# A change to a kernel

A Trainium2 kernel in Tile. Each change is traced through the code before it is run; then its result is given, and at the end why.

## The inputs

From the reference program:

~~~python
kernel_name = 'mk_conv_attn_hybrid_d2_conv_nchw256_2a61af'
~~~

The reference program's inputs, by name, type and shape:

~~~text
x: float32 [8, 256, 32, 32]
L0_conv_norm1_w: float32 [256]
L0_conv_norm1_b: float32 [256]
L0_conv_norm2_w: float32 [256]
L0_conv_norm2_b: float32 [256]
L0_conv_gamma1: float32 [256, 1, 1]
L0_conv_gamma2: float32 [256, 1, 1]
L0_conv_qkv_w: float32 [512, 256]
L0_conv_qkv_g: float32 [512]
L0_conv_qkv_b: float32 [512]
L0_conv_qkv_m: float32 [512]
L0_conv_qkv_v: float32 [512]
L0_conv_pe_w: float32 [256, 1, 3, 3]
L0_conv_pe_g: float32 [256]
L0_conv_pe_b: float32 [256]
L0_conv_pe_m: float32 [256]
L0_conv_pe_v: float32 [256]
L0_conv_proj_w: float32 [256, 256]
L0_conv_proj_g: float32 [256]
L0_conv_proj_b: float32 [256]
L0_conv_proj_m: float32 [256]
L0_conv_proj_v: float32 [256]
L0_conv_pi_w: float32 [1024, 256]
L0_conv_dw_w: float32 [1024, 1, 3, 3]
L0_conv_fft_p: float32 [256, 1, 1, 8, 5]
L0_conv_po_w: float32 [256, 512]
L1_attn_WQ: float32 [256, 256]
L1_attn_WK: float32 [256, 256]
L1_attn_WV: float32 [256, 256]
L1_ffn_Wr: float32 [256, 8]
L1_ffn_br: float32 [8]
L1_ffn_W1: float32 [8, 256, 256]
L1_ffn_b1: float32 [8, 256]
L1_ffn_g1: float32 [8, 256]
L1_ffn_be1: float32 [8, 256]
L1_ffn_m1: float32 [8, 256]
L1_ffn_v1: float32 [8, 256]
L1_ffn_W2: float32 [8, 256, 256]
L1_ffn_b2: float32 [8, 256]
L1_ffn_g2: float32 [8, 256]
L1_ffn_be2: float32 [8, 256]
L1_ffn_m2: float32 [8, 256]
L1_ffn_v2: float32 [8, 256]
L1_ffn_Wo: float32 [8, 256, 256]
L1_ffn_bo: float32 [8, 256]
~~~

## The kernel

This version passes the check below. Parts that the changes do not touch are left out, as marked.

~~~python
import math
from contextlib import ExitStack
import concourse.bass as bass
import concourse.tile as tile
from concourse import mybir
from concourse.masks import make_identity
from concourse._compat import with_exitstack
F32 = mybir.dt.float32
F32R = mybir.dt.float32r
BF16 = mybir.dt.bfloat16
AF = mybir.ActivationFunctionType
ALU = mybir.AluOpType
AX = mybir.AxisListType
PSUM = bass.MemoryType.PSUM
DRAM = bass.MemoryType.DRAM
P = 128
B, C, H, W = 8, 256, 32, 32
N = H * W
HALF = 512
KC = C // P
NH, KD, HD = 4, 32, 64
HID = 2 * C
NE = 8
PS = 8
NT = N // P
QC = 256
BAND = PS * W
BN_EPS = 1e-5
RMS_EPS = 1e-6
LN_EPS = 1e-5
A_EPS = 1e-9
MOE_EPS = 1e-3
_VEC = [
    ("n1w", 2), ("n1b", 2), ("n2w", 2), ("n2b", 2), ("gam1", 2), ("gam2", 2),
    ("qkv_g", 4), ("qkv_b", 4), ("qkv_m", 4), ("qkv_v", 4),
    ("pe_g", 2), ("pe_b", 2), ("pe_m", 2), ("pe_v", 2),
    ("proj_g", 2), ("proj_b", 2), ("proj_m", 2), ("proj_v", 2),
    ("pe_w", 18), ("dw_w", 72),
    ("b1", 16), ("g1", 16), ("be1", 16), ("m1", 16), ("v1", 16),
    ("b2", 16), ("g2", 16), ("be2", 16), ("m2", 16), ("v2", 16),
    ("bo", 16),
]
_VOFF = {}
_n = 0
for _name, _w in _VEC:
# ... lines 46 to 51 stand in the diff
    tc: tile.TileContext,
    x: bass.AP,
    vecs: bass.AP,
    qkv_wT: bass.AP,
    proj_wT: bass.AP,
    pi_wT: bass.AP,
    po_wT: bass.AP,
    fft_pT: bass.AP,
    wqT: bass.AP,
    wkT: bass.AP,
    wvT: bass.AP,
    wr: bass.AP,
    br: bass.AP,
    w1: bass.AP,
    w2: bass.AP,
    wo: bass.AP,
    c_dft: bass.AP,
    c_idft: bass.AP,
    c_sel: bass.AP,
    out: bass.AP,
):
    nc = tc.nc
    xv = x.rearrange("b (k p) h w -> b p k (h w)", p=P)
    ov = out.rearrange("b (k p) h w -> b p k (h w)", p=P)
    const = ctx.enter_context(tc.tile_pool(name="const", bufs=1))
    dram = ctx.enter_context(tc.tile_pool(name="dram", bufs=1, space=DRAM))
    small = ctx.enter_context(tc.tile_pool(name="small", bufs=4))
    vec = const.tile([P, NVEC], F32, name="vec")
    nc.sync.dma_start(vec, vecs)
    def col(name, i=0, n=1):
        o, w = _VOFF[name]
        assert i + n <= w
        return vec[:, o + i : o + i + n]
    def cols(name):
        return col(name, 0, _VOFF[name][1])
    ident = const.tile([P, P], F32, name="ident")
    make_identity(nc, ident)
    mean_c = const.tile([P, P], F32, name="mean_c")
    nc.gpsimd.memset(mean_c, 1.0 / C)
    def const_col(val, name):
        c = const.tile([P, 1], F32, tag=name, name=name)
        nc.gpsimd.memset(c, val)
        return c
    eps_bn = const_col(BN_EPS, "eps_bn")
    eps_rms = const_col(RMS_EPS, "eps_rms")
    eps_ln = const_col(LN_EPS, "eps_ln")
    eps_moe = const_col(MOE_EPS, "eps_moe")
    def bn_fold(g, b, m, v, eps, name, extra=None):
        n = _VOFF[g][1]
        s = const.tile([P, n], F32, tag=f"{name}_s", name=f"{name}_s")
        o = const.tile([P, n], F32, tag=f"{name}_o", name=f"{name}_o")
        nc.scalar.activation(s, cols(v), AF.Sqrt, bias=eps)
        nc.vector.reciprocal(s, s)
        nc.vector.tensor_mul(s, s, cols(g))
        if extra is None:
            nc.vector.tensor_mul(o, cols(m), s)
            nc.vector.tensor_sub(o, cols(b), o)
        else:
            nc.vector.tensor_sub(o, cols(extra), cols(m))
            nc.vector.tensor_mul(o, o, s)
            nc.vector.tensor_add(o, o, cols(b))
        return s, o
    def transpose_rows(p, width, pT, q0, ps_t):
        nj = width // P
        for j0 in range(0, nj, 4):
            jn = min(4, nj - j0)
            tp = ps_t.tile([P, 4, P], F32, tag="tp", name="tp")
# ... lines 119 to 124 stand in the diff
        wpool = l0.enter_context(tc.tile_pool(name="w0", bufs=1))
        one = l0.enter_context(tc.tile_pool(name="one0", bufs=1))
        two = l0.enter_context(tc.tile_pool(name="two0", bufs=2))
        ps_s = l0.enter_context(tc.tile_pool(name="ps_s0", bufs=2, space=PSUM))
        ps_o = l0.enter_context(tc.tile_pool(name="ps_o0", bufs=1, space=PSUM))
        ps_m = l0.enter_context(tc.tile_pool(name="ps_m0", bufs=2, space=PSUM))
        def load_x(b):
            t[b] = two.tile([P, KC, N], F32, tag="t", name="t", bufs=3)
            nc.sync.dma_start(t[b], xv[b])
        load_x(0)
        qkvw = wpool.tile([P, KC, 2 * C], F32, name="qkvw")
        nc.sync.dma_start(qkvw, qkv_wT.rearrange("(k p) o -> p k o", p=P))
        projw = wpool.tile([P, KC, C], F32, name="projw")
        nc.sync.dma_start(projw, proj_wT.rearrange("(k p) o -> p k o", p=P))
        piw = wpool.tile([P, KC, 2 * HID], F32, name="piw")
        nc.sync.dma_start(piw, pi_wT.rearrange("(k p) o -> p k o", p=P))
        pow_ = wpool.tile([P, HID // P, C], F32, name="pow_")
        nc.sync.dma_start(pow_, po_wT.rearrange("(k p) o -> p k o", p=P))
        dft = wpool.tile([P, P], F32, name="dft")
        nc.sync.dma_start(dft, c_dft)
        idft = wpool.tile([P, P], F32, name="idft")
        nc.sync.dma_start(idft, c_idft)
        load_x(1)
        nf = PS * (PS // 2 + 1)
        filt = wpool.tile([P, 2, C], F32, name="filt")
        with tc.tile_pool(name="fset", bufs=1) as fset:
            sel = fset.tile([nf, P], F32, name="sel")
            nc.sync.dma_start(sel, c_sel)
            fp = fset.tile([nf, C], F32, name="fp")
            nc.sync.dma_start(fp, fft_pT)
            fps = ps_m.tile([P, HALF], F32, tag="mm", name="fps")
# ... lines 156 to 168 stand in the diff
        nc.gpsimd.memset(pick, 0.0)
        nc.gpsimd.affine_select(
            out=pick, in_=pick, compare_op=ALU.not_equal, fill=1.0, base=0,
            pattern=[[-1, NH], [0, P]], channel_multiplier=1,
        )
        nc.gpsimd.tensor_copy(pick_m, pick)
        pickr = one.tile([P, NH, HD], F32, tag="full", name="pickr")
        nc.gpsimd.memset(pickr, 0.0)
        for half in range(2):
            nc.gpsimd.affine_select(
                out=pickr, in_=pickr, compare_op=ALU.not_equal, fill=1.0, base=-(4 + 4 * half),
# ... lines 180 to 190 stand in the diff
            return p
        vpad = [padded(f"vpad{i}") for i in range(KC)]
        hpad = [padded(f"hpad{i}") for i in range(2)]
# ... lines 194 to 404 stand in the diff
        nc.sync.dma_start(t[b], t_d[b])
    zpool = ctx.enter_context(tc.tile_pool(name="z", bufs=1))
    wm = ctx.enter_context(tc.tile_pool(name="wm", bufs=1))
    z = [zpool.tile([P, KC, N], F32, tag=f"z{b}", name=f"z{b}") for b in range(B)]
    wrs = wm.tile([P, KC, NE], F32, name="wrs")
    nc.sync.dma_start(wrs, wr.rearrange("(k p) e -> p k e", p=P))
    brs = wm.tile([1, NE], F32, name="brs")
    nc.sync.dma_start(brs, br)
    ones1 = wm.tile([1, P], F32, name="ones1")
    nc.gpsimd.memset(ones1, 1.0)
    wT = wm.tile([NE, N], F32, name="wT")
    def layer_norm(b, work, ps_m):
        for h in range(2):
            hs = slice(h * HALF, (h + 1) * HALF)
            mu = ps_m.tile([P, HALF], F32, tag="mm", name="mu")
            for k in range(KC):
                nc.tensor.matmul(mu, mean_c, t[b][:, k, hs], start=(k == 0), stop=(k == KC - 1))
            sq = work.tile([P, KC, HALF], F32, tag="sq", name="sq")
            for k in range(KC):
                nc.vector.tensor_sub(z[b][:, k, hs], t[b][:, k, hs], mu)
                nc.gpsimd.tensor_mul(sq[:, k, :], z[b][:, k, hs], z[b][:, k, hs])
            var = ps_m.tile([P, HALF], F32, tag="mm", name="var")
            for k in range(KC):
                nc.tensor.matmul(var, mean_c, sq[:, k, :], start=(k == 0), stop=(k == KC - 1))
            r = work.tile([P, HALF], F32, tag="r", name="r")
            nc.scalar.activation(r, var, AF.Sqrt, bias=eps_ln)
            nc.vector.reciprocal(r, r)
            for k in range(KC):
                nc.vector.tensor_mul(z[b][:, k, hs], z[b][:, k, hs], r)
    with ExitStack() as l1:
        wpool = l1.enter_context(tc.tile_pool(name="w1", bufs=1))
        one = l1.enter_context(tc.tile_pool(name="one1", bufs=1))
        two = l1.enter_context(tc.tile_pool(name="two1", bufs=2))
        ps_s = l1.enter_context(tc.tile_pool(name="ps_s1", bufs=2, space=PSUM))
        ps_t = l1.enter_context(tc.tile_pool(name="ps_t1", bufs=2, space=PSUM))
        ps_m = l1.enter_context(tc.tile_pool(name="ps_m1", bufs=2, space=PSUM))
        ws = []
        for nm_, src in (("wq", wqT), ("wk", wkT), ("wv", wvT)):
            w_ = wpool.tile([P, KC, C], F32, tag=nm_, name=nm_)
            nc.sync.dma_start(w_, src.rearrange("(k p) o -> p k o", p=P))
            ws.append(w_)
        wq_s, wk_s, wv_s = ws
        feat = wpool.tile([P, KC, N], F32, name="feat")
        def causal_attention(b):
            layer_norm(b, one, ps_m)
            q = one.tile([P, KC, N], F32, tag="q", name="q")
            kk = one.tile([P, KC, N], F32, tag="k", name="kk")
            for g in range(KC):
                for h in range(2):
                    hs = slice(h * HALF, (h + 1) * HALF)
                    for w_, dst, sc in ((wq_s, q, 1.0 / math.sqrt(C)), (wk_s, kk, 1.0)):
                        pq = ps_m.tile([P, HALF], F32, tag="mm", name="pq1")
                        for k in range(KC):
                            nc.tensor.matmul(
                                pq, w_[:, k, g * P : (g + 1) * P], z[b][:, k, hs], start=(k == 0), stop=(k == KC - 1)
                            )
                        nc.scalar.activation(dst[:, g, hs], pq, AF.Copy, scale=sc)
            v = one.tile([P, NT, C], F32, tag="v", name="v")
            for j in range(0, NT, 2):
                pv = ps_m.tile([P, 2, C], F32, tag="mm", name="pv")
                for i in range(2):
                    js = slice((j + i) * P, (j + i + 1) * P)
                    for k in range(KC):
                        nc.tensor.matmul(pv[:, i, :], z[b][:, k, js], wv_s[:, k, :], start=(k == 0), stop=(k == KC - 1))
                nc.vector.tensor_copy(v[:, j : j + 2, :], pv)
            for qc in range(N // QC):
                nq = QC // P
                pT = one.tile([P, NT, QC], F32, tag="pT", name="pT1")
                for qt in range(nq):
                    i = qc * nq + qt
                    q0 = i * P
                    width = q0 + P
                    s = ps_s.tile([P, N], F32, tag="s", name="s1")
                    for h in range(2):
                        hs = slice(h * HALF, (h + 1) * HALF)
                        for k in range(KC):
                            nc.tensor.matmul(
                                s[:, hs], q[:, k, q0 : q0 + P], kk[:, k, hs], start=(k == 0), stop=(k == KC - 1)
                            )
                    nm = small.tile([P, 1], F32, tag="nm", name="nm1")
                    nc.vector.tensor_reduce(nm, s, AX.X, ALU.max, negate=True)
                    pr = two.tile([P, N], F32, tag="pr", name="pr1")
                    nc.scalar.activation(pr[:, :width], s[:, :width], AF.Exp, bias=nm)
# ... lines 488 to 496 left out
                    sm = small.tile([P, 1], F32, tag="sm", name="sm1")
                    nc.vector.scalar_tensor_tensor(
                        pr[:, :width], s[:, :width], 0.0, pr[:, :width], ALU.not_equal, ALU.mult, accum_out=sm
                    )
                    rs = small.tile([P, 1], F32, tag="rs", name="rs1")
                    nc.vector.tensor_scalar_add(rs, sm, A_EPS)
                    nc.vector.reciprocal(rs, rs)
                    nc.gpsimd.tensor_scalar(pr[:, :width], pr[:, :width], rs, 1.0, ALU.mult, ALU.mult)
                    transpose_rows(pr, width, pT, qt * P, ps_t)
                po = ps_m.tile([P, KC, QC], F32, tag="mm", name="po1")
                nj = (qc + 1) * nq
                for g in range(KC):
                    for j in range(nj):
                        c0 = max(0, j * P - qc * QC)
                        nc.tensor.matmul(
                            po[:, g, c0:], v[:, j, g * P : (g + 1) * P], pT[:, j, c0:], start=(j == 0), stop=(j == nj - 1)
                        )
                tb = t[b][:, :, qc * QC : (qc + 1) * QC]
                nc.vector.tensor_add(tb, tb, po)
        for b in range(B):
            causal_attention(b)
            layer_norm(b, one, ps_m)
# ... lines 519 to 522 left out
        nc.vector.tensor_scalar_mul(feat, feat, 1.0 / B)
        pwT = ps_s.tile([NE, N], F32, tag="s", name="pwT")
        for i in range(NT):
            lg = ps_m.tile([P, NE], F32, tag="mm", name="lg")
# ... lines 527 to 529 left out
            nm = small.tile([P, 1], F32, tag="nm", name="nmg")
            nc.vector.tensor_reduce(nm, lg, AX.X, ALU.max, negate=True)
            ge = small.tile([P, NE], F32, tag="ge", name="ge")
            sm = small.tile([P, 1], F32, tag="sm", name="smg")
            nc.scalar.activation(ge, lg, AF.Exp, bias=nm, accum_out=sm)
            rs = small.tile([P, 1], F32, tag="rs", name="rsg")
            nc.vector.reciprocal(rs, sm)
            nc.vector.tensor_scalar_mul(ge, ge, rs)
            nc.tensor.transpose(pwT[:, i * P : (i + 1) * P], ge, ident)
        nc.vector.tensor_copy(wT, pwT)
    with ExitStack() as l2:
        wp = l2.enter_context(tc.tile_pool(name="we", bufs=2))
        hp = l2.enter_context(tc.tile_pool(name="hp", bufs=2))
        ps = l2.enter_context(tc.tile_pool(name="ps2", bufs=8, space=PSUM))
        s1, o1 = bn_fold("g1", "be1", "m1", "v1", eps_moe, "bn1", extra="b1")
        s2, o2 = bn_fold("g2", "be2", "m2", "v2", eps_moe, "bn2", extra="b2")
        sel8 = hp.tile([NE, NE, P], F32, name="sel8", bufs=1)
# ... lines 547 to 556 left out
        for e in range(NE):
            w1s = wp.tile([P, KC, C], F32, tag="w1s", name="w1s")
            nc.sync.dma_start(w1s, w1[e].rearrange("(k p) o -> p k o", p=P))
            w2s = wp.tile([P, KC, C], F32, tag="w2s", name="w2s")
            nc.sync.dma_start(w2s, w2[e].rearrange("(k p) o -> p k o", p=P))
            wos = wp.tile([P, KC, C], F32, tag="wos", name="wos")
            nc.sync.dma_start(wos, wo[e].rearrange("(k p) o -> p k o", p=P))
            wb = wp.tile([P, N], F32, tag="wb", name="wb")
            for h in range(2):
                hs = slice(h * HALF, (h + 1) * HALF)
                pw = ps.tile([P, HALF], F32, tag="mm", name="pw")
                nc.tensor.matmul(pw, sel8[:, e, :], wT[:, hs], start=True, stop=True)
                nc.scalar.copy(wb[:, hs], pw)
            for b in range(B):
                for h in range(2):
                    hs = slice(h * HALF, (h + 1) * HALF)
                    def layer(dst, w_, src, sc, bi):
                        for g in range(KC):
                            pm = ps.tile([P, HALF], F32, tag="mm", name="pm")
                            for k in range(KC):
                                nc.tensor.matmul(
                                    pm, w_[:, k, g * P : (g + 1) * P], src[:, k, :], start=(k == 0), stop=(k == KC - 1)
                                )
                            c = KC * e + g
                            nc.scalar.activation(
                                dst[:, g, :], pm, AF.Relu, bias=bi[:, c : c + 1], scale=sc[:, c : c + 1]
                            )
                    h1 = hp.tile([P, KC, HALF], F32, tag="h1", name="h1")
                    layer(h1, w1s, z[b][:, :, hs], s1, o1)
                    h2 = hp.tile([P, KC, HALF], F32, tag="h2", name="h2")
                    layer(h2, w2s, h1, s2, o2)
                    for g in range(KC):
                        py = ps.tile([P, HALF], F32, tag="mm", name="pye")
                        for k in range(KC):
                            nc.tensor.matmul(
                                py, wos[:, k, g * P : (g + 1) * P], h2[:, k, :], start=(k == 0), stop=(k == KC - 1)
                            )
                        y = hp.tile([P, HALF], F32, tag="y", name="y", bufs=3)
                        nc.vector.scalar_tensor_tensor(
                            y, py, col("bo", KC * e + g), wb[:, hs], ALU.add, ALU.mult
                        )
                        nc.gpsimd.tensor_add(t[b][:, g, hs], t[b][:, g, hs], y)
# ... lines 599 to 604 left out
def _dft_constants(np):
    ps, nv = PS, PS // 2 + 1
    yy, xx = np.meshgrid(np.arange(ps), np.arange(ps), indexing="ij")
    basis, sel = [], []
    for v in range(nv):
        for u in range(ps):
            edge = v in (0, ps // 2)
            if edge and u > ps // 2:
                continue
            alone = edge and u in (0, ps // 2)
            row = np.zeros((ps, nv))
            row[u, v] += 0.5 if edge else 1.0
            if edge:
                row[(-u) % ps, v] += 0.5
            phase = 2.0 * np.pi * (u * yy + v * xx) / ps
            norm = np.sqrt((1.0 if alone else 2.0) / (ps * ps))
            basis.append(norm * np.cos(phase))
            sel.append(row)
            if not alone:
                basis.append(norm * np.sin(phase))
                sel.append(row)
    n = ps * ps
    basis, sel = np.stack(basis), np.stack(sel).reshape(n, ps * nv)
    dft = np.zeros((ps, 2, ps, 2, n))
    for k in range(2):
        dft[:, k, :, k, :] = basis.transpose(1, 2, 0)
    dft = dft.reshape(2 * n, 2 * n)
    sel = np.concatenate([sel, sel]).T
    return [np.ascontiguousarray(a, dtype=np.float32) for a in (dft, dft.T, sel)]
def kernel(**inputs):
# ... lines 635 to 637 left out
    from concourse import mybir as _mybir
    from concourse.bass_utils import run_bass_kernel_spmd as _run
    i = {k: _np.asarray(v) for k, v in inputs.items()}
    l0, l1 = "L0_conv_", "L1_ffn_"
    perm = _np.arange(C + 2 * NH * KD).reshape(NH, 2 * KD + HD)
    perm = _np.concatenate(
        [perm[:, :KD].reshape(-1), perm[:, KD : 2 * KD].reshape(-1), perm[:, 2 * KD :].reshape(-1)]
# ... lines 645 to 649 left out
    v = {
        "n1w": groups(i[l0 + "norm1_w"]), "n1b": groups(i[l0 + "norm1_b"]),
        "n2w": groups(i[l0 + "norm2_w"]), "n2b": groups(i[l0 + "norm2_b"]),
        "gam1": groups(i[l0 + "gamma1"]), "gam2": groups(i[l0 + "gamma2"]),
        "pe_w": taps(i[l0 + "pe_w"]), "dw_w": taps(i[l0 + "dw_w"]), "bo": groups(i[l1 + "bo"]),
# ... lines 655 to 662 left out
    dft, idft, sel = _dft_constants(_np)
    given = {
        "x": i["x"],
        "vecs": _np.concatenate([v[name] for name, _ in _VEC], axis=1),
# ... lines 667 to 670 left out
        "fft_pT": i[l0 + "fft_p"].reshape(C, -1).T,
# ... lines 672 to 679 left out
        "c_dft": dft,
        "c_idft": idft,
# ... lines 682 to 684 left out
    arrays, args = {}, []
    for name in _ARRAYS:
        a = _np.ascontiguousarray(given[name])
        arrays[f"in_{name}_dram"] = a
        args.append(nc.dram_tensor(f"in_{name}_dram", a.shape, _mybir.dt.from_np(a.dtype), kind="ExternalInput").ap())
    args.append(nc.dram_tensor("out_0_dram", (B, C, H, W), F32, kind="ExternalOutput").ap())
    with _tile.TileContext(nc) as tc:
        conv_attn_hybrid_kernel(tc, *args)
    r = _run(nc, [arrays], core_ids=[0])
    return r.results[0]["out_0_dram"]
~~~

## The check

Each version is built for the chip and then run in the instruction-level simulator with its race detector on. The run must end, and the outputs must be finite and agree with the reference within bounds. A version can fail by a data race, a semaphore race, a deadlock, NaN or inf, wrong values, a read of memory that it has not written, or a refusal by the build. The simulator fills memory that was never written with NaN and refuses most reads of bytes that still belong to an earlier tile. Tile gives a tile its slot at its first write; tiles of one tag take their slots in the order in which the code first writes them, while other ready work may be reordered; a deadlock over slots is found when the kernel is built. The race detector takes semaphore waits and drains, with what follows from them, as order. Queue order serves between TensorE's matmuls and transposes, except in the row-tile case below; on another engine it does not order a compute instruction's write after an earlier compute instruction's read, whatever the distance. It also counts as data races, when nothing orders them, two engines on one PSUM bank and 32-partition quadrant, reads included; two matmuls from different row tiles of one tiling mode into one bank and quadrant; and two Pool instructions in which different Q7 cores both read or both write the same 16 partitions, the cores being counted from each operand's start partition. A wait on an engine's compute instruction covers its earlier compute instructions. Most reads of SBUF or PSUM bytes last written under another tensor's name are refused, padding included.

## Change 1, to the kernel above

~~~diff
--- before.py
+++ after.py
@@ -46,6 +46,14 @@
     _VOFF[_name] = (_n, _w)
     _n += _w
 NVEC = _n
+class InOrder:
+    def __init__(self, tc, engine):
+        self._tc, self._engine = tc, engine
+    def __getattr__(self, name):
+        method = getattr(self._engine, name)
+        def call(*args, **kwargs):
+            return self._tc.keep_in_program_order(method(*args, **kwargs))
+        return call
 @with_exitstack
 def conv_attn_hybrid_kernel(
     ctx: ExitStack,
@@ -119,6 +127,7 @@
             for j in range(jn):
                 nc.tensor.transpose(tp[:, j, :], p[:, (j0 + j) * P : (j0 + j + 1) * P], ident)
             nc.scalar.copy(pT[:, j0 : j0 + jn, q0 : q0 + P], tp[:, :jn, :])
+    pe, act, dve, pool = (InOrder(tc, e) for e in (nc.tensor, nc.scalar, nc.vector, nc.gpsimd))
     t_d = [dram.tile([P, KC, N], F32, tag=f"td{b}", name=f"td{b}") for b in range(B)]
     t = [None] * B
     with ExitStack() as l0:
@@ -156,13 +165,34 @@
             nc.tensor.matmul(fps[:, :C], sel, fp, start=True, stop=True)
             nc.vector.tensor_copy(filt[:, 0, :], fps[:, :C])
             nc.vector.tensor_copy(filt[:, 1, :], fps[:, :C])
+        def through(w, bname, n, name):
+            ps = ps_m.tile([P, HALF], F32, tag="mm", name="thr")
+            for g in range(n):
+                for k in range(KC):
+                    nc.tensor.matmul(
+                        ps[:, g : g + 1], w[:, k, g * P : (g + 1) * P], col(bname, k), start=(k == 0), stop=(k == KC - 1)
+                    )
+            r = const.tile([P, n], F32, tag=name, name=name)
+            nc.vector.tensor_copy(r, ps[:, :n])
+            return r
         qkv_s, qkv_o = bn_fold("qkv_g", "qkv_b", "qkv_m", "qkv_v", eps_bn, "qkv")
+        qkv_n = through(qkvw, "n1b", 4, "qkv_n")
+        nc.vector.tensor_mul(qkv_n, qkv_n, qkv_s)
+        nc.vector.tensor_add(qkv_o, qkv_o, qkv_n)
         nc.vector.tensor_scalar_mul(qkv_s[:, 0:1], qkv_s[:, 0:1], KD ** -0.5)
         nc.vector.tensor_scalar_mul(qkv_o[:, 0:1], qkv_o[:, 0:1], KD ** -0.5)
         pe_s, pe_o = bn_fold("pe_g", "pe_b", "pe_m", "pe_v", eps_bn, "pe")
+        pe_w = const.tile([P, KC, 9], F32, name="pe_w")
+        for g in range(KC):
+            nc.vector.tensor_scalar_mul(pe_w[:, g, :], col("pe_w", 9 * g, 9), pe_s[:, g : g + 1])
         proj_s, proj_o = bn_fold("proj_g", "proj_b", "proj_m", "proj_v", eps_bn, "proj")
         nc.vector.tensor_mul(proj_s, proj_s, cols("gam1"))
         nc.vector.tensor_mul(proj_o, proj_o, cols("gam1"))
+        ng = HID // P
+        pi_o = through(piw, "n2b", 2 * ng, "pi_o")
+        dw_w = cols("dw_w").rearrange("p (g k) -> p g k", k=9)
+        dw_o = const.tile([P, 2 * ng], F32, name="dw_o")
+        nc.vector.tensor_mul(dw_o, pi_o, dw_w[:, :, 4])
         pick_m = wpool.tile([P, NH, P], F32R, name="pick_m")
         pick_r = wpool.tile([P, NH // 2, P], F32R, name="pick_r")
         pick = one.tile([P, NH, P], F32, tag="full", name="pick")
@@ -180,11 +210,8 @@
                 pattern=[[-1, NH], [0, HD]], channel_multiplier=1,
             )
         nc.gpsimd.tensor_copy(pick_r.rearrange("p a (b c) -> p (a b) c", c=HD), pickr)
-        stat = []
-        for i in range(2):
-            st = wpool.tile([P, N], F32R, name=f"stat{i}")
-            nc.gpsimd.memset(st.bitcast(F32), 0.0)
-            stat.append(st)
+        stat = wpool.tile([P, N], F32R, name="stat")
+        nc.gpsimd.memset(stat.bitcast(F32), 0.0)
         def padded(name):
             p = one.tile([P, H + 2, W + 2], F32, tag=name, name=name)
             nc.gpsimd.memset(p, 0.0)
@@ -194,211 +221,316 @@
         def interior(p, h):
             r = H // 2
             return p[:, 1 + h * r : 1 + (h + 1) * r, 1 : 1 + W]
-        def dwconv(dst, p, wname, g):
-            d3 = dst.rearrange("p (h w) -> p h w", w=W)
-            for k in range(9):
-                src = p[:, k // 3 : k // 3 + H, k % 3 : k % 3 + W]
-                wk = col(wname, 9 * g + k)
-                if k == 0:
-                    nc.vector.tensor_scalar_mul(d3, src, wk)
-                else:
-                    nc.vector.scalar_tensor_tensor(d3, src, wk, d3, ALU.mult, ALU.add)
-        def rms_norm(b, wname, bname):
-            xn = one.tile([P, KC, N], F32, tag="xn", name="xn")
+        def rows(ap):
+            return ap.rearrange("p (h w) -> p h w", w=W)
+        def tap(dst, p, w, k):
+            src = p[:, k // 3 : k // 3 + H, k % 3 : k % 3 + W]
+            dve.scalar_tensor_tensor(rows(dst), src, w[:, k : k + 1], rows(dst), ALU.mult, ALU.add)
+        OTHERS = (0, 1, 2, 3, 5, 6, 7, 8)
+        def rms_norm(b, wname, xn):
             for h in range(2):
                 hs = slice(h * HALF, (h + 1) * HALF)
-                sq = two.tile([P, KC, HALF], F32, tag="sq", name="sq", bufs=1)
-                for k in range(KC):
-                    nc.gpsimd.tensor_mul(sq[:, k, :], t[b][:, k, hs], t[b][:, k, hs])
+                sq = one.tile([P, KC, HALF], F32, tag="full", name="sq")
+                act.activation(sq, t[b][:, :, hs], AF.Square)
                 ms = ps_m.tile([P, HALF], F32, tag="mm", name="ms")
                 for k in range(KC):
-                    nc.tensor.matmul(ms, mean_c, sq[:, k, :], start=(k == 0), stop=(k == KC - 1))
-                r = two.tile([P, HALF], F32, tag="r", name="r", bufs=1)
-                nc.scalar.activation(r, ms, AF.Sqrt, bias=eps_rms)
-                nc.vector.reciprocal(r, r)
+                    pe.matmul(ms, mean_c, sq[:, k, :], start=(k == 0), stop=(k == KC - 1))
+                r = two.tile([P, HALF], F32, tag="rs", name="r")
+                act.activation(r, ms, AF.Sqrt, bias=eps_rms)
+                yield 2.0
+                dve.reciprocal(r, r)
                 for k in range(KC):
-                    nc.vector.tensor_mul(xn[:, k, hs], t[b][:, k, hs], r)
-                    nc.scalar.activation(
-                        xn[:, k, hs], xn[:, k, hs], AF.Identity, bias=col(bname, k), scale=col(wname, k)
-                    )
-            return xn
+                    dve.scalar_tensor_tensor(xn[:, k, hs], t[b][:, k, hs], col(wname, k), r, ALU.mult, ALU.mult)
+                yield 3.0
         def conv1x1(ps, w, o0, src, hs):
             for k in range(KC):
-                nc.tensor.matmul(
+                pe.matmul(
                     ps, w[:, k, o0 : o0 + P], src[:, k, hs], start=(k == 0), stop=(k == KC - 1)
                 )
-        def attention(b):
-            xn = rms_norm(b, "n1w", "n1b")
-            qst = one.tile([P, NH, N], F32R, tag="qst", name="qst")
-            kst = one.tile([P, NH, N], F32R, tag="kst", name="kst")
-            o = one.tile([P, KC, N], F32, tag="o", name="o")
-            for g in range(4):
-                full = one.tile([P, N], F32, tag="full", name="full") if g < 2 else o[:, g - 2, :]
-                for h in range(2):
-                    hs = slice(h * HALF, (h + 1) * HALF)
-                    pq = ps_m.tile([P, HALF], F32, tag="mm", name="pq")
-                    conv1x1(pq, qkvw, g * P, xn, hs)
-                    dst = full[:, hs]
-                    nc.scalar.activation(
-                        dst, pq, AF.Identity, bias=qkv_o[:, g : g + 1], scale=qkv_s[:, g : g + 1]
-                    )
-                    if g >= 2:
-                        nc.gpsimd.tensor_copy(interior(vpad[g - 2], h), dst.rearrange("p (h w) -> p h w", w=W))
-                if g < 2:
-                    hi = one.tile([P, N], F32R, tag="hi", name="hi")
-                    nc.gpsimd.tensor_copy(hi, full)
-                    lo = one.tile([P, N], F32R, tag="lo", name="lo")
-                    nc.gpsimd.tensor_sub(lo, full, hi.bitcast(F32))
-                    for r in range(4):
-                        src, dst = ((hi, lo, hi, lo)[r], qst) if g == 0 else ((hi, hi, lo, lo)[r], kst)
-                        for hd in range(NH):
-                            nc.sync.dma_start(
-                                dst[r * KD : (r + 1) * KD, hd, :].bitcast(F32), src[hd * KD : (hd + 1) * KD, :].bitcast(F32)
-                            )
-            vT = one.tile([P, NT, C], F32, tag="vT", name="vT")
+        att = {}
+        hid_of = {}
+        xn2 = {}
+        def qkv_group(b, g, dst):
+            for h in range(2):
+                hs = slice(h * HALF, (h + 1) * HALF)
+                pq = ps_m.tile([P, HALF], F32, tag="mm", name="pq")
+                conv1x1(pq, qkvw, g * P, att[b]["xn"], hs)
+                act.activation(dst[:, hs], pq, AF.Identity, bias=qkv_o[:, g : g + 1], scale=qkv_s[:, g : g + 1])
+                yield 1.7
+        def queries_keys(b):
+            att[b] = {"xn": one.tile([P, KC, N], F32, tag="xn", name="xn")}
+            yield from rms_norm(b, "n1w", att[b]["xn"])
+            for g in range(2):
+                full = one.tile([P, N], F32, tag="full", name="full")
+                yield from qkv_group(b, g, full)
+                hi = one.tile([P, N], F32R, tag=f"hi{g}", name="hi")
+                pool.tensor_copy(hi, full)
+                lo = one.tile([P, N], F32R, tag=f"lo{g}", name="lo")
+                pool.tensor_sub(lo, full, hi.bitcast(F32))
+                att[b][g] = (hi, lo)
+        def stack(b):
+            for g in range(2):
+                hi, lo = att[b][g]
+                name = ("qst", "kst")[g]
+                att[b][name] = st = one.tile([P, NH, N], F32R, tag=name, name=name)
+                for r in range(4):
+                    src = (hi, lo, hi, lo)[r] if g == 0 else (hi, hi, lo, lo)[r]
+                    for hd in range(NH):
+                        nc.sync.dma_start(
+                            st[r * KD : (r + 1) * KD, hd, :].bitcast(F32), src[hd * KD : (hd + 1) * KD, :].bitcast(F32)
+                        )
+        def values(b):
+            vT = att[b]["vT"] = one.tile([P, NT, C], F32, tag="vT", name="vT")
             for g in range(KC):
+                full = one.tile([P, N], F32, tag="full", name="vfull")
+                yield from qkv_group(b, 2 + g, full)
+                pool.tensor_copy(vpad[g][:, 1 : 1 + H, 1 : 1 + W], rows(full))
                 for j0 in range(0, NT, 4):
                     tp = ps_m.tile([P, 4, P], F32, tag="mm", name="tpv")
                     for j in range(4):
-                        nc.tensor.transpose(tp[:, j, :], o[:, g, (j0 + j) * P : (j0 + j + 1) * P], ident)
-                    nc.vector.tensor_copy(vT[:, j0 : j0 + 4, g * P : (g + 1) * P], tp)
+                        pe.transpose(tp[:, j, :], full[:, (j0 + j) * P : (j0 + j + 1) * P], ident)
+                    act.copy(vT[:, j0 : j0 + 4, g * P : (g + 1) * P], tp)
+                    yield 0.5
+        def v_conv(b):
+            o = att[b]["o"] = one.tile([P, KC, N], F32, tag="o", name="o")
             for g in range(KC):
-                dwconv(o[:, g, :], vpad[g], "pe_w", g)
-                nc.scalar.activation(
-                    o[:, g, :], o[:, g, :], AF.Identity, bias=pe_o[:, g : g + 1], scale=pe_s[:, g : g + 1]
-                )
-            yield
-            st = stat[b % 2]
+                mid = vpad[g][:, 1 : 1 + H, 1 : 1 + W]
+                act.activation(rows(o[:, g, :]), mid, AF.Identity, bias=pe_o[:, g : g + 1], scale=pe_w[:, g, 4:5])
+            for g in range(KC):
+                for k in OTHERS:
+                    tap(o[:, g, :], vpad[g], pe_w[:, g, :], k)
+                    yield 1.3
+        def maxima(b):
+            qst, kst = att[b]["qst"], att[b]["kst"]
             nq = HALF // P
-            for half in range(2):
-                tq = ps_m.tile([P, 4, P], F32, tag="mm", name="tq")
-                for i in range(nq):
-                    qt = half * nq + i
-                    qs = slice(qt * P, (qt + 1) * P)
-                    sg = small.tile([P, 3, NH], F32, tag="sg", name="sg")
-                    sm = small.tile([P, NH], F32, tag="sm", name="sm")
-                    for hd in range(NH):
-                        s = ps_s.tile([P, N], F32, tag="s", name="sa")
-                        for h in range(2):
-                            hs = slice(h * HALF, (h + 1) * HALF)
-                            nc.tensor.matmul(s[:, hs], qst[:, hd, qs], kst[:, hd, hs], start=True, stop=True)
-                        nm = sg[:, 0, hd : hd + 1]
-                        nc.vector.tensor_reduce(nm.bitcast(F32R), s, AX.X, ALU.max, negate=True)
-                        junk = two.tile([P, N], BF16, tag="junk", name="junk")
-                        nc.scalar.activation(junk, s, AF.Exp, bias=nm, accum_out=sm[:, hd : hd + 1])
-                    nc.vector.reciprocal(sm, sm)
-                    nc.vector.tensor_copy(sg[:, 1, :].bitcast(F32R), sm)
-                    nc.vector.tensor_sub(sg[:, 2, :].bitcast(F32R), sm, sg[:, 1, :])
-                    nc.tensor.transpose(tq[: 3 * NH, i, :], sg.rearrange("p a b -> p (a b)"), ident)
-                    yield
-                nc.vector.tensor_copy(
-                    st[: 3 * NH, half * HALF : (half + 1) * HALF].rearrange("p (a b) -> p a b", b=P), tq[: 3 * NH]
-                )
-            for half in range(2):
-                qs = slice(half * HALF, (half + 1) * HALF)
-                po = [ps_o.tile([P, HALF], F32, tag=f"po{i}", name=f"po{i}") for i in range(NH // 2)]
-                for j in range(NT):
-                    ks = slice(j * P, (j + 1) * P)
-                    for pair in range(NH // 2):
-                        s = ps_s.tile([P, 2, HALF], F32, tag="s", name="sb")
-                        for i in range(2):
-                            hd = 2 * pair + i
-                            nc.tensor.matmul(s[:, i, :], kst[:, hd, ks], qst[:, hd, qs], start=True, stop=False)
-                            nc.tensor.matmul(s[:, i, :], pick_m[:, hd, :], st[:, qs], start=False, stop=True)
-                        pT = two.tile([P, 2, HALF], F32, tag="pT", name="pT", bufs=3)
-                        nc.scalar.activation(pT, s, AF.Exp)
-                        for i in range(2):
-                            hd = 2 * pair + i
-                            nc.tensor.matmul(
-                                po[pair][i * HD : (i + 1) * HD, :],
-                                vT[:, j, hd * HD : (hd + 1) * HD],
-                                pT[:, i, :],
-                                start=(j == 0),
-                                stop=(j == NT - 1),
-                            )
-                    if j % 2:
-                        yield
+            tq = {}
+            late = []
+            def sums(qt, sg, sm):
+                half, i = divmod(qt, nq)
+                if i == 0:
+                    tq[half] = ps_o.tile([P, 4, P], F32, tag="po0", name="tq")
+                dve.reciprocal(sm, sm)
+                dve.tensor_copy(sg[:, 1, :].bitcast(F32R), sm)
+                dve.tensor_sub(sg[:, 2, :].bitcast(F32R), sm, sg[:, 1, :])
+                pe.transpose(tq[half][: 3 * NH, i, :], sg.rearrange("p a b -> p (a b)"), ident)
+                if i == nq - 1:
+                    dve.tensor_copy(
+                        stat[: 3 * NH, half * HALF : (half + 1) * HALF].rearrange("p (a b) -> p a b", b=P),
+                        tq[half][: 3 * NH],
+                    )
+            for qt in range(NT):
+                qs = slice(qt * P, (qt + 1) * P)
+                sg = small.tile([P, 3, NH], F32, tag="sg", name="sg")
+                sm = small.tile([P, NH], F32, tag="sm", name="sm")
+                for hd in range(NH):
+                    s = ps_s.tile([P, N], F32, tag="s", name="sa")
+                    for h in range(2):
+                        hs = slice(h * HALF, (h + 1) * HALF)
+                        pe.matmul(s[:, hs], qst[:, hd, qs], kst[:, hd, hs], start=True, stop=True)
+                    nm = sg[:, 0, hd : hd + 1]
+                    dve.tensor_reduce(nm.bitcast(F32R), s, AX.X, ALU.max, negate=True)
+                    act.activation(s, s, AF.Exp, bias=nm, accum_out=sm[:, hd : hd + 1])
+                    if hd == 1 and late:
+                        sums(*late.pop())
+                    yield 1.35
+                late.append((qt, sg, sm))
+            sums(*late.pop())
+        def attend(b, half):
+            qst, kst, vT = (att[b][n] for n in ("qst", "kst", "vT"))
+            qs = slice(half * HALF, (half + 1) * HALF)
+            po = [ps_o.tile([P, HALF], F32, tag=f"po{i}", name=f"po{i}") for i in range(NH // 2)]
+            def product(j, pair, pT):
+                for i in range(2):
+                    hd = 2 * pair + i
+                    pe.matmul(
+                        po[pair][i * HD : (i + 1) * HD, :],
+                        vT[:, j, hd * HD : (hd + 1) * HD],
+                        pT[:, i, :],
+                        start=(j == 0),
+                        stop=(j == NT - 1),
+                    )
+            late = None
+            rss = []
+            for j in range(NT):
+                ks = slice(j * P, (j + 1) * P)
                 for pair in range(NH // 2):
-                    rb = ps_m.tile([P, HALF], F32, tag="mm", name="rb")
-                    nc.tensor.matmul(rb, pick_r[:, pair, :], st[:, qs], start=True, stop=True)
-                    rs = two.tile([P, HALF], F32, tag="rs", name="rs", bufs=1)
-                    nc.scalar.copy(rs, rb)
-                    nc.vector.tensor_mul(rs, po[pair], rs)
-                    nc.vector.tensor_add(o[:, pair, qs], o[:, pair, qs], rs)
-            for g in range(KC):
-                for h in range(2):
-                    hs = slice(h * HALF, (h + 1) * HALF)
+                    s = ps_s.tile([P, 2, HALF], F32, tag="s", name="sb")
+                    for i in range(2):
+                        hd = 2 * pair + i
+                        pe.matmul(s[:, i, :], kst[:, hd, ks], qst[:, hd, qs], start=True, stop=False)
+                        pe.matmul(s[:, i, :], pick_m[:, hd, :], stat[:, qs], start=False, stop=True)
+                    pT = two.tile([P, 2, HALF], F32, tag="pT", name="pT")
+                    act.activation(pT, s, AF.Exp)
+                    if late:
+                        product(*late)
+                    late = (j, pair, pT)
+                    if j == NT - 2:
+                        rb = ps_m.tile([P, HALF], F32, tag="mm", name="rb")
+                        pe.matmul(rb, pick_r[:, pair, :], stat[:, qs], start=True, stop=True)
+                        rs = two.tile([P, HALF], F32, tag="rs", name="rs")
+                        act.copy(rs, rb)
+                        rss.append(rs)
+                    yield 1.8
+            product(*late)
+            o = att[b]["o"]
+            for pair, rs in enumerate(rss):
+                dve.tensor_mul(rs, po[pair], rs)
+                dve.tensor_add(o[:, pair, qs], o[:, pair, qs], rs)
+            yield 1.0
+        def project(b):
+            for h in range(2):
+                hs = slice(h * HALF, (h + 1) * HALF)
+                for g in range(KC):
                     pp = ps_m.tile([P, HALF], F32, tag="mm", name="pp")
-                    conv1x1(pp, projw, g * P, o, hs)
+                    conv1x1(pp, projw, g * P, att[b]["o"], hs)
                     a = two.tile([P, HALF], F32, tag="ev", name="a")
-                    nc.scalar.activation(
+                    act.activation(
                         a, pp, AF.Identity, bias=proj_o[:, g : g + 1], scale=proj_s[:, g : g + 1]
                     )
-                    nc.gpsimd.tensor_add(t[b][:, g, hs], t[b][:, g, hs], a)
-        def ffn(b):
-            xn = rms_norm(b, "n2w", "n2b")
-            yield
-            ng = HID // P
-            hid = []
+                    pool.tensor_add(t[b][:, g, hs], t[b][:, g, hs], a)
+                    yield 1.7
+        def norm2(b):
+            xn2[b] = one.tile([P, KC, N], F32, tag="xn2", name="xn2")
+            yield from rms_norm(b, "n2w", xn2[b])
+        def open_group(b, n):
+            pad = hpad[n % 2]
+            if n < ng:
+                dst = two.tile([P, N], F32, tag="hid", name="x1", bufs=ng + 1)
+            else:
+                dst = two.tile([P, N], F32, tag="conv", name="conv", bufs=3)
+            for h in range(2):
+                hs = slice(h * HALF, (h + 1) * HALF)
+                ph = ps_m.tile([P, HALF], F32, tag="mm", name="ph")
+                conv1x1(ph, piw, n * P, xn2[b], hs)
+                act.activation(interior(pad, h), rows(ph), AF.Identity, bias=pi_o[:, n : n + 1])
+                act.activation(dst[:, hs], ph, AF.Identity, bias=dw_o[:, n : n + 1], scale=dw_w[:, n, 4:5])
+            return pad, dst
+        def hidden(b, lead):
+            cur = None
+            for i, us in enumerate(lead):
+                if i == 11:
+                    cur = open_group(b, 0)
+                yield us
+            if cur is None:
+                cur = open_group(b, 0)
+            hid = hid_of[b] = {"h": [], "out": [], "done": 0, "gelu": False}
+            for n in range(2 * ng):
+                pad, dst = cur
+                for i, k in enumerate(OTHERS):
+                    if i == 3 and n + 1 < 2 * ng:
+                        cur = open_group(b, n + 1)
+                    tap(dst, pad, dw_w[:, n, :], k)
+                    yield 1.3
+                hid["h"].append(dst)
+                gate(b)
+        def gate(b):
+            hid = hid_of[b]
+            if hid["gelu"]:
+                while ng + hid["done"] < len(hid["h"]):
+                    g = hid["done"]
+                    prod = two.tile([P, N], F32, tag="hid", name="hid", bufs=ng + 1)
+                    blocks = prod.rearrange("p (n k r c) -> p k n r c", r=PS, k=2, c=W // 2)
+                    a, b2 = (hid["h"][j].rearrange("p (n r k c) -> p k n r c", r=PS, k=2, c=W // 2) for j in (g, ng + g))
+                    for k in range(2):
+                        pool.tensor_mul(blocks[:, k], a[:, k], b2[:, k])
+                    hid["out"].append(prod)
+                    hid["done"] += 1
+        def gelu(b):
+            hid = hid_of[b]
+            assert len(hid["h"]) >= ng
             for g in range(ng):
-                halves = []
-                for side in range(2):
-                    og = side * ng + g
-                    pad = hpad[side]
-                    for h in range(2):
-                        hs = slice(h * HALF, (h + 1) * HALF)
-                        ph = ps_m.tile([P, HALF], F32, tag="mm", name="ph")
-                        conv1x1(ph, piw, og * P, xn, hs)
-                        nc.scalar.copy(interior(pad, h), ph.rearrange("p (h w) -> p h w", w=W))
-                    dst = two.tile([P, N], F32, tag="conv", name="conv", bufs=3)
-                    dwconv(dst, pad, "dw_w", og)
-                    halves.append(dst.rearrange("p (n r k c) -> p k n r c", r=PS, k=2, c=W // 2))
-                    yield
-                act = two.tile([P, N], F32, tag="hid", name="hid", bufs=ng)
-                blocks = act.rearrange("p (n k r c) -> p k n r c", r=PS, k=2, c=W // 2)
-                for k in range(2):
-                    nc.scalar.activation(blocks[:, k], halves[0][:, k], AF.Gelu)
-                    nc.gpsimd.tensor_mul(blocks[:, k], blocks[:, k], halves[1][:, k])
-                hid.append(act)
-            for n in range(H // PS):
+                act.activation(hid["h"][g], hid["h"][g], AF.Gelu)
+            hid["gelu"] = True
+            gate(b)
+        def spectrum(b):
+            hid = hid_of[b]["out"]
+            nb = H // PS
+            def first(n):
                 pz = ps_m.tile([P, 2, C], F32, tag="mm", name="pz")
                 for k in range(2):
                     for g in range(ng):
-                        nc.tensor.matmul(
-                            pz[:, k, :], hid[g][:, (2 * n + k) * P : (2 * n + k + 1) * P], pow_[:, g, :], start=(g == 0), stop=(g == ng - 1)
-                        )
+                        blk = hid[g][:, (2 * n + k) * P : (2 * n + k + 1) * P]
+                        pe.matmul(pz[:, k, :], blk, pow_[:, g, :], start=(g == 0), stop=(g == ng - 1))
                 z = two.tile([P, 2, C], F32, tag="ev", name="zf")
-                nc.scalar.copy(z, pz)
+                act.copy(z, pz)
+                return z
+            def second(z):
                 pf = ps_m.tile([P, 2, C], F32, tag="mm", name="pf")
-                nc.tensor.matmul(pf, dft, z, start=True, stop=True)
-                gf = two.tile([P, 2, C], F32, tag="gf", name="gf")
-                nc.vector.tensor_mul(gf, pf, filt)
-                py = ps_m.tile([P, KC, PS, 2, W // 2], F32, tag="mm", name="py")
+                pe.matmul(pf, dft, z, start=True, stop=True)
+                gf = two.tile([P, 2, C], F32, tag="rs", name="gf")
+                dve.tensor_mul(gf, pf, filt)
+                return gf
+            def third(n, gf):
+                py = ps_o.tile([P, KC, PS, 2, W // 2], F32, tag="po1", name="py")
                 for g in range(KC):
                     for k in range(2):
-                        nc.tensor.matmul(
-                            py[:, g, :, k, :], gf[:, k, g * P : (g + 1) * P], idft, start=True, stop=True
-                        )
+                        pe.matmul(py[:, g, :, k, :], gf[:, k, g * P : (g + 1) * P], idft, start=True, stop=True)
                 for g in range(KC):
                     tb = t[b][:, g, n * BAND : (n + 1) * BAND]
-                    nc.vector.scalar_tensor_tensor(
+                    dve.scalar_tensor_tensor(
                         tb, py[:, g].rearrange("p r k c -> p (r k c)"), col("gam2", g), tb, ALU.mult, ALU.add
                     )
-                yield
-        for _ in attention(0):
-            pass
-        load_x(2)
-        for b in range(B):
-            steps = ffn(b)
-            if b + 1 < B:
-                for i, _ in enumerate(attention(b + 1)):
-                    if i % 4 != 3:
-                        next(steps, None)
-            for _ in steps:
-                pass
+            z, gf = {}, {}
+            for n in range(nb + 2):
+                if n < nb:
+                    z[n] = first(n)
+                    yield 3.5
+                if 1 <= n <= nb:
+                    gf[n - 1] = second(z.pop(n - 1))
+                    yield 0.9
+                if n >= 2:
+                    third(n - 2, gf.pop(n - 2))
+                    yield 0.9
             nc.sync.dma_start(t_d[b], t[b])
             if b + 3 < B:
                 load_x(b + 3)
+        def together(main, side, ratio):
+            a = s = 0.0
+            for us in main:
+                a += us
+                while side is not None and s < ratio * a:
+                    step = next(side, None)
+                    if step is None:
+                        side = None
+                    else:
+                        s += step
+            for _ in side or ():
+                pass
+        def stage_a(i):
+            if i >= 1:
+                yield from norm2(i - 1)
+            if i >= 2:
+                yield from spectrum(i - 2)
+        def stage_b(i):
+            yield from attend(i, 0)
+            if i + 1 < B:
+                yield from queries_keys(i + 1)
+            yield from attend(i, 1)
+            if i >= 1:
+                gelu(i - 1)
+            if i + 1 < B:
+                stack(i + 1)
+            yield from project(i)
+            if i + 1 < B:
+                yield from values(i + 1)
+        for _ in queries_keys(0):
+            pass
+        stack(0)
+        for _ in values(0):
+            pass
+        load_x(2)
+        for i in range(B):
+            together(maxima(i), stage_a(i), 0.8)
+            if i == 0:
+                together(stage_b(i), v_conv(i), 0.5)
+            else:
+                together(stage_b(i), hidden(i - 1, v_conv(i)), 1.2)
+        for _ in norm2(B - 1):
+            pass
+        together(hidden(B - 1, ()), spectrum(B - 2), 0.5)
+        gelu(B - 1)
+        for _ in spectrum(B - 1):
+            pass
     resid = ctx.enter_context(tc.tile_pool(name="resid", bufs=1))
     for b in range(B):
         t[b] = resid.tile([P, KC, N], F32, tag=f"t{b}", name=f"t{b}")
~~~

### Trace

1. Hunks in diff order.
- `InOrder`: every wrapped engine call goes through `tc.keep_in_program_order`. `pe, act, dve, pool` are such wrappers.
- `through`: a PSUM tile of tag `mm`, with const tiles `qkv_n` and `pi_o`. New const tiles `pe_w` and `dw_o`.
- `stat` becomes one tile instead of two.
- `rms_norm` loses its bias and puts `sq` in tag `full` and `r` in tag `rs`.
- Attention is split into `queries_keys`, `stack`, `values`, `v_conv`, `maxima`, `attend` and `project`. Its tags include `xn`, `hi0/1`, `lo0/1`, `qst`, `kst`, `vT`, `o`, `po0`, `po1`.
- FFN is split into `norm2`, `open_group`, `hidden`, `gate`, `gelu` and `spectrum`. Its tags include `hid` (bufs=ng+1=5), `conv` (bufs=3), `ev`, `rs`, `po1`.
- `together` interleaves generators by estimated microseconds.

2. Do the folded biases keep the values? `qkv_n` is the sum over channels of W times n1b. It is multiplied by `qkv_s` and added to `qkv_o` before the `KD ** -0.5` scaling. For the FFN, the pad interior gets `pi_o` and the border stays zero. The centre tap gives `ph*w4 + pi_o*w4`, which is what `dw_o` supplies. `v_conv` uses `pe_w = taps*pe_s` with bias `pe_o`. The algebra closes.

3. Is `through` sound in one bank? Each column's group ends before the next one starts. A later start clears bits, not data, as the Trainium skill's PSUM page states. Columns 0..n-1 are all written before `tensor_copy(r, ps[:, :n])`. Closed.

4. PSUM banks: `ps_s` is 2 slots of 2 banks, `ps_o` is tags `po0` and `po1`, and `ps_m` is 2. The total is 8. `activation(s, s, ...)` writes fp32 into PSUM from ScalarE, which is legal. No Pool call takes a PSUM operand: `pool.tensor_copy` reads `full`, and `pool.tensor_add` reads `a`.

5. SBUF in bytes per partition.
- w0: 4096+2048+8192+4096+512+512+2048+2048+1024+4096 = 28672.
- one0: full 4096, four pads 4640*4 = 18560, xn and xn2 16384, hi/lo 16384, qst and kst 32768, vT and o 16384, total 104576.
- two0: t 24576, rs 4096, pT 8192, ev 4096, hid 20480, conv 12288, total 73728.
- const is about 3040 with the later folds, small about 768, and fset 1536 for a while.

The sum is 212320, against about 208 KiB. It fits, narrowly.

6. Is `o` complete before it is used? At i=0 with ratio 0.5, some taps come after `attend(0,0)` adds into `o`. The centre activation is issued first and all later steps are additions, so the order does not matter. `project` comes at a = 76.4, by which time the bound on s is 38.2, above the 20.8 that `v_conv` takes. Closed.

7. Tag `full` (one slot): each `sq`, `full` and `vfull` is read by issued work before the next is written. `rs`: `attend` holds two tiles to its end, and the side generator `hidden` takes none. Closed.

8. Tag `conv`, bufs=3. `open_group` takes `conv` for n=4,5,6,7, so n=7 is the fourth tile. Its first write is `act.activation(dst[:, hs], ph, ...)`. The slot it needs is that of n=4, whose last reader is `pool.tensor_mul(blocks[:, k], a[:, k], b2[:, k])` in `gate`. `gate` does nothing until `hid["gelu"]` is set, which `gelu` does after its four activations. Can `open_group(b, 7)` be issued before `gelu(b)`?

9. Time of `gelu(i-1)` for i=1, in `stage_b(1)`.
- `attend(1,0)`: 16*1.8 + 1.0 = 29.8.
- `queries_keys(2)`: 2*(2+3) + 4*1.7 = 16.8.
- `attend(1,1)`: 29.8.

The main total is a = 76.4 at the last yield before `gelu(0)`. At that yield the side runs until s >= 1.2*76.4 = 91.68. All side steps are 1.3, so 70 steps give 91.0 and 71 are taken. The lead `v_conv(1)` uses 16, leaving 55 taps. First group: taps 0..7, with `open_group(0, 1)` before tap 3. Middle group n=3: taps 24..31. Group n=6: taps 48..55, with `if i == 3 and n + 1 < 2 * ng: cur = open_group(b, n + 1)` before tap 51. Tap 51 is among the 55 issued, so `open_group(0, 7)` precedes `gelu(0)` in the code.

10. Consequence on ACT. `open_group` and `gelu` both go through `act`, which keeps program order. The write of conv n=7 waits for the slot of conv n=4. That slot waits for the Pool product with g=0. Its first read operand `hid["h"][0]` is released to it only after the Gelu activation, since the multiply is issued after it and reads what it writes. That activation stands behind the blocked write on ACT. The cycle is closed. The other slots, n=5 and n=6, are held by the same later gate.

11. Could an earlier release break it? `hid["h"]` keeps conv n=4 for `gate`, and at `gelu` time len(h)=6, so gate issues products 0 and 1 only then. Nothing issued before tap 51 finishes the use of conv n=4. The body of `keep_in_program_order` is not shown; its name and the class name state the order used here. If ACT could be reordered, Gelu could move ahead of the stalled write.

12. Remaining places. In stage_b(7) there is no `queries_keys`, so a = 59.6 and s is about 71.5. That gives 56 steps, of which 40 are taps, and this one is safe. At the end, `together(hidden(B - 1, ()), spectrum(B - 2), 0.5)` runs all of `hidden(7)` before `gelu(B - 1)`, the same fourth-tile wait whatever the ratio. There also, x1 n=1 needs a `hid` slot still held by products of batch 6, which `first(3)` reads later. The `pz` bank of `first(3)` waits for ACT calls queued behind that write, which makes another cycle.

13. Weighing. Values, banks and space close. The `conv` slot cycle is met at i=1, arises from fixed counts rather than timing, and recurs at the end. The forecast is a deadlock over slots, found when the kernel is built. The only doubt is what the ordering helper really enforces.

Verdict before the run: it deadlocks (chance of passing: 6 in 100).

### Result

The version deadlocked.

~~~text
DeadlockException: Deadlock detected!
Tile t_2233 (needed by I-2234, InstDMACopy from kernel.py::142) is waiting for a slot of tag 't' (without tag= or offset=, a tile's tag is its name) of pool 'two0' (bufs=3); all of that tag's slots are held by t_106, t_120, t_350.
Tile conv_1777 (needed by I-1782, InstActivation from kernel.py::55) is waiting for a slot of tag 'conv' (without tag= or offset=, a tile's tag is its name) of pool 'two0' (bufs=3); all of that tag's slots are held by conv_1573, conv_1641, conv_1705.
If the tiles on a line above must be live at the same time, raise bufs= for their tag or give some of them another tag.
  line 823, in kernel: with _tile.TileContext(nc) as tc:
~~~

## Trying a fix

Steps 8 to 10 found this fault. `conv_1777`, needed by I-1782, is the fourth `conv` tile; `conv_1573`, `conv_1641` and `conv_1705` hold bufs=3 until Gelu. The `t_2233` line is a consequence. Step 9 blames the 1.2 pacing; step 12 names both cycles at the end, mended here too.

~~~diff
--- before.py
+++ after.py
@@ -525,9 +525,12 @@
                 together(stage_b(i), v_conv(i), 0.5)
             else:
-                together(stage_b(i), hidden(i - 1, v_conv(i)), 1.2)
+                together(stage_b(i), hidden(i - 1, v_conv(i)), 1.1)
         for _ in norm2(B - 1):
             pass
-        together(hidden(B - 1, ()), spectrum(B - 2), 0.5)
-        gelu(B - 1)
+        for _ in spectrum(B - 2):
+            pass
+        for i, _ in enumerate(hidden(B - 1, ())):
+            if i == len(OTHERS) * (ng + 1):
+                gelu(B - 1)
         for _ in spectrum(B - 1):
             pass
~~~

At 1.1, 65 side steps precede Gelu for i=1 to 6, fewer than the 68 that open group 7. At i=7 there are 51, and the `len(hid["h"]) >= ng` assertion needs 49. The last batch runs Gelu with five groups finished, after `spectrum(B - 2)` has issued every read of the old `hid` tiles. No tile is added, so 212320 bytes stands. Numerical or race faults hidden by the deadlock remain the risk. Chance of passing: 83 in 100.

The patched version passed the check.

The pass shows that the changed ratio and the reordered tail together leave no deadlock; neither was tested alone, and the patched version was not run on a chip. It cures the fault. It gives up the interleaving of `hidden(B - 1, ())` with `spectrum(B - 2)` in code order. The ratio 1.1 is tuned: a changed step estimate could bring the wait back, so a guard at `open_group(b, n + 1)` in `hidden` would be sturdier.

## Why change 1 failed

The deciding rule comes from the message and the code: a slot is never freed when its last reader, here the Pool multiply, needs an instruction, here the Gelu, that stands behind the write waiting for that slot on an engine kept in program order, and the other slots of the tag are held in the same way. Before the change, each `g` took two `conv` tiles and issued their Gelu and multiply readers before the next pair, so `bufs=3` sufficed, and no call went through `InOrder`.

On a chip. The build stops while the instructions are being ordered, so no program exists and nothing reaches a chip.

The trace in hindsight. Steps 8 to 10 decided it, and the recount agrees: 71 side steps, with tap 51 before `gelu(0)`. Step 11 rested on a guess about `keep_in_program_order`, whose body is not printed; the result fits program order on ACT. Step 12's "s is about 71.5" is the bound 1.2 * 59.6 = 71.52, and its 56 steps and 40 taps are right. Its two waits at the end were never run by themselves: the message shows neither, and the patched version, which runs `spectrum(6)` first and `gelu(7)` inside the loop over `hidden(7)`, has neither ordering.

To carry over. When generators are interleaved by estimated times and engines are held to program order, count the tiles of each tag issued before the call that lets their readers be issued. Check that count against `bufs` in every round, including the tail after the loop.
